# A change to a kernel

A Trainium2 kernel in Tile for eight cores. Each change is traced through the code before it is run; then its result is given, and at the end why.

## The reference

~~~python
import numpy as np
import jax
import jax.numpy as jnp
def _softmax(x, axis=-1):
    return jax.nn.softmax(x, axis=axis)
def _gelu(x):
    return jax.nn.gelu(x, approximate=True)
def _silu(x):
    return jax.nn.silu(x)
def _sigmoid(x):
    return jax.nn.sigmoid(x)
def _layernorm(x, axis=-1, eps=1e-05):
    m = jnp.mean(x, axis=axis, keepdims=True)
    v = jnp.var(x, axis=axis, keepdims=True)
    return (x - m) / jnp.sqrt(v + eps)
def _scatter_add(tgt, idx, src, axis=0):
    return tgt.at[idx].add(src)
def _segment_sum(src, seg, n):
    return jax.ops.segment_sum(src, seg, n)
kernel_name = 'mk_macaron_d1_jaxref_r4_7e7b45'
def setup_float32(seed: int=0):
    np.random.seed(seed)
    _w = jnp.asarray
    def _L0_attn_setup():
        import jax, jax.numpy as jnp
        import numpy as np
        DT = 0.01
        DAMP_MIN = 0.0005
        BATCH, SEQ, D_IN, N_STATE = (16, 512, 256, 128)
        key = jax.random.key(0)
        k1, k2, k3, k4, k5 = jax.random.split(key, 5)
        u = jax.random.normal(k1, (BATCH, SEQ, D_IN), jnp.float32)
        A_real = jnp.minimum(jax.random.normal(k2, (N_STATE,), jnp.float32) * 0.1 - DAMP_MIN, -DAMP_MIN)
        A_imag = jax.random.normal(k3, (N_STATE,), jnp.float32)
        B = jax.random.normal(k4, (N_STATE, D_IN), jnp.float32) * 0.02
        C = jax.random.normal(k5, (D_IN, N_STATE), jnp.float32) * 0.02
        return {'u': u, 'A_real': A_real, 'A_imag': A_imag, 'B': B, 'C': C}
    _L0_attn_in = _L0_attn_setup()
    def _L0_ffn_setup():
        import jax, jax.numpy as jnp
        import numpy as np
        B, S, D, E, F = (2, 512, 256, 8, 1024)
        key = jax.random.key(0)
        ks = jax.random.split(key, 4)
        return {'hidden_states': jax.random.normal(ks[0], (B, S, D), dtype=jnp.float32), 'Wr': jax.random.normal(ks[1], (D, E), dtype=jnp.float32) * (1.0 / np.sqrt(D)), 'W1': jax.random.normal(ks[2], (E, D, F), dtype=jnp.float32) * (1.0 / np.sqrt(D)), 'b1': jnp.zeros((E, F), dtype=jnp.float32), 'W2': jax.random.normal(ks[3], (E, F, D), dtype=jnp.float32) * (1.0 / np.sqrt(F)), 'b2': jnp.zeros((E, D), dtype=jnp.float32)}
    _L0_ffn_in = _L0_ffn_setup()
    _d = {'L0_attn_u': _L0_attn_in['u'], 'L0_attn_A_real': _L0_attn_in['A_real'], 'L0_attn_A_imag': _L0_attn_in['A_imag'], 'L0_attn_B': _L0_attn_in['B'], 'L0_attn_C': _L0_attn_in['C'], 'L0_ffn_Wr': _L0_ffn_in['Wr'], 'L0_ffn_W1': _L0_ffn_in['W1'], 'L0_ffn_b1': _L0_ffn_in['b1'], 'L0_ffn_W2': _L0_ffn_in['W2'], 'L0_ffn_b2': _L0_ffn_in['b2']}
    _x0 = _d['L0_attn_u']
    _d['L0_attn_u'] = jax.random.normal(jax.random.fold_in(jax.random.key(0), 1), (1, 4096, 256), dtype=_x0.dtype)
    del _x0
    return _d
def reference_float32(L0_attn_u, L0_attn_A_real, L0_attn_A_imag, L0_attn_B, L0_attn_C, L0_ffn_Wr, L0_ffn_W1, L0_ffn_b1, L0_ffn_W2, L0_ffn_b2):
    def _L0_attn_ref(u, A_real, A_imag, B, C):
        import jax, jax.numpy as jnp
        import numpy as np
        DT = 0.01
        DAMP_MIN = 0.0005
        BATCH, SEQ, D_IN, N_STATE = (16, 512, 256, 128)
        dt = jnp.float32(DT)
        a = (A_real + 1j * A_imag).astype(jnp.complex64)
        denom = 1.0 - dt / 2 * a
        a_disc = (1.0 + dt / 2 * a) / denom
        B_disc = jnp.sqrt(dt) * B.astype(jnp.complex64) / denom[:, None]
        Bu = jnp.einsum('btd,nd->tbn', u, B_disc)
        def step(h, bu_t):
            h = a_disc * h + bu_t
            return (h, h)
        h0 = jnp.zeros((u.shape[0], a.shape[0]), jnp.complex64)
        _, hs = jax.lax.scan(step, h0, Bu)
        y = jnp.einsum('tbn,dn->btd', hs.real, C)
        return y
    def _L0_ffn_ref(hidden_states, Wr, W1, b1, W2, b2):
        import jax, jax.numpy as jnp
        import numpy as np
        B, S, D, E, F = (2, 512, 256, 8, 1024)
        b, s, d = hidden_states.shape
        e = Wr.shape[1]
        x = hidden_states.reshape(b * s, d)
        router_logits = x @ Wr
        router_probs = jax.nn.softmax(router_logits, axis=-1)
        expert_idx = jnp.argmax(router_probs, axis=-1)
        p_max = jnp.max(router_probs, axis=-1, keepdims=True)
        def expert_mlp(w1, bb1, w2, bb2):
            h = jax.nn.gelu(x @ w1 + bb1, approximate=False)
            return h @ w2 + bb2
        outs = jax.vmap(expert_mlp)(W1, b1, W2, b2)
        onehot = jax.nn.one_hot(expert_idx, e, dtype=x.dtype)
        next_states = jnp.einsum('te,etd->td', onehot, outs)
        out = p_max * next_states
        return out.reshape(b, s, d)
    x = L0_attn_u
    x = x + 0.5 * _L0_ffn_ref(_layernorm(x, axis=-1), L0_ffn_Wr, L0_ffn_W1, L0_ffn_b1, L0_ffn_W2, L0_ffn_b2)
    x = x + _L0_attn_ref(_layernorm(x, axis=-1), L0_attn_A_real, L0_attn_A_imag, L0_attn_B, L0_attn_C)
    x = x + 0.5 * _L0_ffn_ref(_layernorm(x, axis=-1), L0_ffn_Wr, L0_ffn_W1, L0_ffn_b1, L0_ffn_W2, L0_ffn_b2)
    return x
_drawn_inputs = setup_float32
def setup_float32(seed=0):
    import zlib
    import numpy as np
    out = dict(_drawn_inputs(seed))
    spreads = {'L0_ffn_b1': (0.0, 0.279), 'L0_ffn_b2': (0.0, 0.1)}
    factors = {}
    for name, (base, spread) in spreads.items():
        noise = np.random.default_rng([zlib.crc32(name.encode()), seed]).standard_normal(out[name].shape)
        drawn = base * np.exp(spread * noise) if base else spread * noise
        out[name] = jnp.asarray(drawn.astype(out[name].dtype))
    for name, factor in factors.items():
        out[name] = (out[name] * factor).astype(out[name].dtype)
    return out
def setup_inputs():
    return {k: jnp.asarray(v).astype(jnp.bfloat16) for k, v in setup_float32(0).items()}
def reference(**inputs):
    out = reference_float32(**{k: v.astype(jnp.float32) for k, v in inputs.items()})
    return jax.tree.map(lambda v: v.astype(jnp.bfloat16), out)
~~~

## The kernel

This version passes the check below. Parts that the changes do not touch are left out, as marked.

~~~python
import math
from concourse import mybir
import concourse.bass as bass
from concourse.libnrt import PhysicalAddress, get_dma_mask_from_physical, logical_to_physical_core_id
F32 = mybir.dt.float32
BF16 = mybir.dt.bfloat16
F16 = mybir.dt.float16
ALU = mybir.AluOpType
ACTF = mybir.ActivationFunctionType
AX = mybir.AxisListType
E = 8
CAP = 64
def input_shard_spec():
    return {"L0_attn_u": (None, ("core_a", "core_b", "hbm"), None)}
class K:
    def __init__(self, tc, ins, outs, const, work, psum):
        self.tc, self.nc, self.ins, self.outs = tc, tc.nc, ins, outs
        self.c, self.w, self.ps = const, work, psum
    def bank(self, name, shape=None, dtype=F32, tag="h"):
        shape = shape or [128, 512]
        return self.ps.tile(shape, dtype, name=name, tag=tag)
    def loads(self):
        nc, c, ins = self.nc, self.c, self.ins
        self.x = c.tile([128, 4, 256], BF16, name="x")
        xin = ins["L0_attn_u"][0].rearrange("(p j) d -> p j d", j=4)
        for h in range(2):
            nc.sync.dma_start(out=self.x[:, 2 * h:2 * h + 2], in_=xin[:, 2 * h:2 * h + 2])
        self.wr = c.tile([128, 2, 8], BF16, name="wr")
        nc.scalar.dma_start(out=self.wr[:], in_=ins["L0_ffn_Wr"].rearrange("(k p) e -> p k e", p=128))
        self.bmat = c.tile([128, 256], BF16, name="bmat")
        self.cmat = c.tile([128, 2, 128], BF16, name="cmat")
        self.b1r = c.tile([64, 128], BF16, name="b1r")
        self.ari = c.tile([128, 2], BF16, name="ari")
        self.w1 = c.tile([128, 8, 2, 1024], BF16, name="w1")
        self.w2 = c.tile([128, 8, 8, 256], BF16, name="w2")
        self.b2 = c.tile([8, 256], BF16, name="b2")
        w1 = lambda e: nc.sync.dma_start(out=self.w1[:, e], in_=ins["L0_ffn_W1"][e].rearrange("(k p) f -> p k f", p=128))
        w1(0)
        for e in range(E):
            if e < E - 1:
                w1(e + 1)
            nc.sync.dma_start(out=self.w2[:, e], in_=ins["L0_ffn_W2"][e].rearrange("(k p) d -> p k d", p=128))
            if e == 0:
                nc.sync.dma_start(out=self.ari[:, 0:1], in_=ins["L0_attn_A_real"].rearrange("(n o) -> n o", o=1))
                nc.sync.dma_start(out=self.ari[:, 1:2], in_=ins["L0_attn_A_imag"].rearrange("(n o) -> n o", o=1))
                nc.sync.dma_start(out=self.b1r[:], in_=ins["L0_ffn_b1"].rearrange("e (k p) -> (e k) p", p=128))
            if e == 3:
                nc.sync.dma_start(out=self.b2[:], in_=ins["L0_ffn_b2"][:, :])
                nc.sync.dma_start(out=self.bmat[:], in_=ins["L0_attn_B"][:, :])
                nc.sync.dma_start(out=self.cmat[:], in_=ins["L0_attn_C"].rearrange("(k p) n -> p k n", p=128))
    def consts(self):
        nc, c = self.nc, self.c
        warm = c.tile([128, 1], F32, name="warm")
        nc.vector.memset(warm[:], 0.0)
        nc.scalar.activation(out=warm[:], in_=warm[:], func=ACTF.Gelu)
        self.ident = c.tile([128, 128], BF16, name="ident")
        nc.gpsimd.memset(self.ident[:], 1.0)
        nc.gpsimd.affine_select(out=self.ident[:], in_=self.ident[:], compare_op=ALU.is_equal, fill=0.0,
                                base=0, pattern=[[-1, 128]], channel_multiplier=1)
        self.ltri = c.tile([128, 128], BF16, name="ltri")
        nc.gpsimd.memset(self.ltri[:], 1.0)
        nc.gpsimd.affine_select(out=self.ltri[:], in_=self.ltri[:], compare_op=ALU.is_gt, fill=0.0,
                                base=0, pattern=[[1, 128]], channel_multiplier=-1)
        self.ones = c.tile([128, 128], BF16, name="ones")
        nc.vector.memset(self.ones[:], 1.0)
        self.idle = c.tile([128, 512], BF16, name="idle")
        nc.vector.memset(self.idle[:], 0.0)
        self.ones16 = c.tile([128, 64], F16, name="ones16")
        nc.vector.memset(self.ones16[:], 1.0)
        self.iota = c.tile([128, 512], F16, name="iota")
        nc.gpsimd.iota(self.iota[:], pattern=[[256, 8], [1, 64]], base=0, channel_multiplier=0,
                       allow_small_or_imprecise_dtypes=True)
        self.e256 = c.tile([1, 4, 8], BF16, name="e256")
        nc.gpsimd.iota(self.e256[:], pattern=[[0, 4], [256, 8]], base=0, channel_multiplier=0,
                       allow_small_or_imprecise_dtypes=True)
        self.rev = c.tile([128, 8], F32, name="rev")
        nc.gpsimd.iota(self.rev[:], pattern=[[-1, 8]], base=8, channel_multiplier=0,
                       allow_small_or_imprecise_dtypes=True)
        self.full = c.tile([128, 8], F32, name="full")
        nc.gpsimd.iota(self.full[:], pattern=[[256, 8]], base=CAP, channel_multiplier=0,
                       allow_small_or_imprecise_dtypes=True)
        self.up8 = c.tile([1, 8], F32, name="up8")
        nc.gpsimd.iota(self.up8[:], pattern=[[1, 8]], base=1, channel_multiplier=0,
                       allow_small_or_imprecise_dtypes=True)
        self.dn8 = c.tile([1, 8], F32, name="dn8")
        nc.gpsimd.iota(self.dn8[:], pattern=[[1, 8]], base=-8, channel_multiplier=0,
                       allow_small_or_imprecise_dtypes=True)
        self.ptsc = c.tile([128, 8], F32, name="ptsc")
        for s in range(2):
            nc.gpsimd.iota(self.ptsc[64 * s:64 * s + 64, :], pattern=[[256, 8]], base=0, channel_multiplier=1,
                           allow_small_or_imprecise_dtypes=True)
        self.mhalf = c.tile([128, 4], F32, name="mhalf")
        nc.gpsimd.memset(self.mhalf[:], -0.5)
    def warm(self, n):
        for _ in range(n):
            t = self.bank("idle_out")
            self.nc.tensor.matmul(t[:], lhsT=self.ones[:], rhs=self.idle[:], start=True, stop=True)
    def consts2(self):
        nc, c = self.nc, self.c
        bps = self.bank("bps", [128, 64], BF16)
        nc.tensor.transpose(bps[:], self.b1r[:], self.ident[0:64, 0:64])
        self.b1 = c.tile([128, 8, 8], F32, name="b1")
        nc.vector.tensor_copy(out=self.b1[:].rearrange("p e k -> p (e k)"), in_=bps[:])
    def consts3(self):
        nc, c = self.nc, self.c
        self.bt = c.tile([128, 2, 128], BF16, name="bt")
        self.ct = c.tile([128, 266], BF16, name="ct")
        tp = self.bank("tpb", [128, 2, 2, 128], BF16, tag="m")
        for k in range(2):
            nc.tensor.transpose(tp[:, 0, k], self.bmat[:, k * 128:(k + 1) * 128], self.ident[:])
            nc.tensor.transpose(tp[:, 1, k], self.cmat[:, k, :], self.ident[:])
        nc.scalar.copy(out=self.bt[:], in_=tp[:, 0])
        nc.scalar.copy(out=self.ct[:, 0:256].rearrange("p (k d) -> p k d", k=2), in_=tp[:, 1])
    def consts4(self):
        nc = self.nc
        cw = self.bank("cw", [128, 10], tag="m")
        for i in range(4):
            nc.tensor.matmul(cw[:], lhsT=self.cmat[:, i % 2, :], rhs=self.wrh[:, i // 2, i % 2, :], start=(i == 0), stop=(i == 3))
        nc.scalar.copy(out=self.ct[:, 256:266], in_=cw[:])
    def tables(self):
        nc, c = self.nc, self.c
        g = nc.gpsimd
        TT = lambda o, a, b, op: g.tensor_tensor(out=o, in0=a, in1=b, op=op)
        t = lambda n, *w: c.tile([128, *(w or (1,))], F32, name=n)
        cneg1, chalf = t("cneg1"), t("chalf")
        g.memset(cneg1[:], -1.0)
        g.memset(chalf[:], 0.5)
        z = t("z", 2)
        g.tensor_scalar(out=z[:], in0=self.ari[:], scalar1=0.005, scalar2=0.0, op0=ALU.mult, op1=ALU.add)
        zr, zi = z[:, 0:1], z[:, 1:2]
        mp, sq, den, rden = t("mp", 2), t("sq", 2), t("den"), t("rden")
        g.tensor_scalar(out=mp[:, 0:1], in0=zr, scalar1=-1.0, scalar2=1.0, op0=ALU.mult, op1=ALU.add)
        g.tensor_scalar(out=mp[:, 1:2], in0=zr, scalar1=1.0, scalar2=1.0, op0=ALU.mult, op1=ALU.add)
        omz, opz = mp[:, 0:1], mp[:, 1:2]
        TT(sq[:, 0:1], omz, omz, ALU.mult)
        TT(sq[:, 1:2], zi, zi, ALU.mult)
        TT(den[:], sq[:, 0:1], sq[:, 1:2], ALU.add)
        TT(rden[:], den[:], cneg1[:], ALU.pow)
        self.tab = (z, mp, sq, rden, cneg1, chalf)
    def tables_a(self):
        nc, c = self.nc, self.c
        g = nc.gpsimd
        TT = lambda o, a, b, op: g.tensor_tensor(out=o, in0=a, in1=b, op=op)
        t = lambda n, *w: c.tile([128, *(w or (1,))], F32, name=n)
        z, mp, sq, rden, cneg1, chalf = self.tab
        zi, omz, opz = z[:, 1:2], mp[:, 0:1], mp[:, 1:2]
        a, be, tmp = t("a", 2), t("be", 2), t("tmp", 2)
        TT(tmp[:, 0:1], opz, omz, ALU.mult)
        TT(tmp[:, 0:1], tmp[:, 0:1], sq[:, 1:2], ALU.subtract)
        TT(tmp[:, 1:2], zi, zi, ALU.add)
        TT(a[:], tmp[:], rden[:].to_broadcast([128, 2]), ALU.mult)
        TT(be[:, 0:1], omz, rden[:], ALU.mult)
        TT(be[:, 1:2], zi, rden[:], ALU.mult)
        g.tensor_scalar(out=be[:], in0=be[:], scalar1=0.1, scalar2=0.0, op0=ALU.mult, op1=ALU.add)
        self.nbi = t("nbi")
        g.tensor_scalar(out=self.nbi[:], in0=be[:, 1:2], scalar1=-1.0, scalar2=0.0, op0=ALU.mult, op1=ALU.add)
        self.be = be
        a2, r2, self.r, rr = t("a2", 2), t("r2"), t("r"), t("rr")
        TT(a2[:], a[:], a[:], ALU.mult)
        TT(r2[:], a2[:, 0:1], a2[:, 1:2], ALU.add)
        g.tensor_scalar(out=r2[:], in0=r2[:], scalar1=1e-30, scalar2=0.0, op0=ALU.max, op1=ALU.add)
        TT(self.r[:], r2[:], chalf[:], ALU.pow)
        TT(rr[:], self.r[:], cneg1[:], ALU.pow)
        self.a, self.rr = a, rr
    def cmul(self, eng, out, x, p, L, s=""):
        t = lambda n, *w: self.c.tile([128, *w], F32, name=n + s, tag=n + s)
        s1, s2 = t("s1", 2, 256), t("s2", 2, 256)
        eng.tensor_tensor(out=s1[:, :, 0:L], in0=x, in1=p[:, 0:1].to_broadcast([128, 2, L]), op=ALU.mult)
        eng.tensor_tensor(out=s2[:, :, 0:L], in0=x[:, ::-1], in1=p[:, 1:2].to_broadcast([128, 2, L]), op=ALU.mult)
        eng.tensor_tensor(out=out[:, 0], in0=s1[:, 0, 0:L], in1=s2[:, 0, 0:L], op=ALU.subtract)
        eng.tensor_tensor(out=out[:, 1], in0=s1[:, 1, 0:L], in1=s2[:, 1, 0:L], op=ALU.add)
    def tables_b(self):
        nc, c = self.nc, self.c
        g = nc.gpsimd
        TT = lambda o, a, b, op: g.tensor_tensor(out=o, in0=a, in1=b, op=op)
        t = lambda n, *w: c.tile([128, *(w or (1,))], F32, name=n)
        self.u, self.rt = t("u", 2, 513), t("rt", 513)
        u, rt = self.u, self.rt
        g.memset(u[:, 0, 0:1], 1.0)
        g.memset(u[:, 1, 0:1], 0.0)
        g.memset(rt[:, 0:1], 1.0)
        TT(u[:, :, 1], self.a[:], self.rr[:].to_broadcast([128, 2]), ALU.mult)
        g.tensor_copy(out=rt[:, 1:2], in_=self.r[:])
        L = 1
        while L < 256:
            lo, hi = slice(1, L + 1), slice(L + 1, 2 * L + 1)
            self.cmul(g, u[:, :, hi], u[:, :, lo], u[:, :, L:L + 1], L)
            TT(rt[:, hi], rt[:, lo], rt[:, L:L + 1].to_broadcast([128, L]), ALU.mult)
            L *= 2
    def tables_v(self):
        nc, u, rt = self.nc, self.u, self.rt
        lo, hi = slice(1, 257), slice(257, 513)
        m = self.c.tile([128, 2, 256], F32, name="um")
        pr, pi = u[:, 0, 256:257], u[:, 1, 256:257]
        nc.scalar.activation(out=m[:, 0], in_=u[:, 1, lo], func=ACTF.Copy, scale=pi)
        nc.scalar.activation(out=m[:, 1], in_=u[:, 1, lo], func=ACTF.Copy, scale=pr)
        nc.scalar.activation(out=rt[:, hi], in_=rt[:, lo], func=ACTF.Copy, scale=rt[:, 256:257])
        self.um = m
    def tables_v2(self):
        nc, u, m = self.nc, self.u, self.um
        lo, hi = slice(1, 257), slice(257, 513)
        pr, pi = u[:, 0, 256:257], u[:, 1, 256:257]
        nc.vector.scalar_tensor_tensor(out=u[:, 0, hi], in0=u[:, 0, lo], scalar=pr, in1=m[:, 0], op0=ALU.mult, op1=ALU.subtract)
        nc.vector.scalar_tensor_tensor(out=u[:, 1, hi], in0=u[:, 0, lo], scalar=pi, in1=m[:, 1], op0=ALU.mult, op1=ALU.add)
    def tables_c(self):
        u, rt, c = self.u, self.rt, self.c
        TT = lambda o, a, b, op: self.nc.gpsimd.tensor_tensor(out=o, in0=a, in1=b, op=op)
        rev = lambda ap: ap[:, ::-1].rearrange("n (p j) -> n j p", j=4)
        self.atv = c.tile([128, 2, 4, 128], BF16, name="atv")
        for i in range(2):
            TT(self.atv[:, i], rev(u[:, i, 0:512]), rev(rt[:, 0:512]), ALU.mult)
    def tables_d(self):
        nc, c = self.nc, self.c
        g = nc.gpsimd
        TT = lambda o, a, b, op: g.tensor_tensor(out=o, in0=a, in1=b, op=op)
        t = lambda n, *w: c.tile([128, *(w or (1,))], F32, name=n)
# ... lines 217 to 229 left out
    def tables_e(self):
        nc, c = self.nc, self.c
        g = nc.gpsimd
        cr = self.cr
        t = lambda n, *w: c.tile([128, *(w or (1,))], F32, name=n)
# ... lines 235 to 242 left out
    def tables_late(self):
        nc, c = self.nc, self.c
        self.ub = c.tile([128, 2, 512], F16, name="ub")
        self.ubt = c.tile([128, 2, 512], F32, name="ubt")
        ui = self.u[:, 1, 0:512]
        nc.scalar.activation(out=self.ubt[:, 0], in_=ui, func=ACTF.Copy, scale=self.nbi[:])
        nc.scalar.activation(out=self.ubt[:, 1], in_=ui, func=ACTF.Copy, scale=self.be[:, 0:1])
    def tables_ub(self):
        for i in range(2):
            self.nc.vector.scalar_tensor_tensor(out=self.ub[:, i], in0=self.u[:, 0, 0:512], scalar=self.be[:, i:i + 1], in1=self.ubt[:, i],
                                                op0=ALU.mult, op1=ALU.add)
    def tables_kt(self):
        nc = self.nc
        self.kt = self.c.tile([128, 2, 4, 128], BF16, name="kt")
        tp = self.bank("tpk", [128, 2, 4, 128], BF16, tag="m")
        for i in range(2):
            for j in range(4):
                nc.tensor.transpose(tp[:, i, j], self.atv[:, i, j], self.ident[:])
        nc.scalar.copy(out=self.kt[:], in_=tp[:])
    def rstd_of(self, var, s, n):
        g = self.nc.gpsimd
        rstd = self.w.tile([128, n], F32, name=f"rstd{s}")
        ve = self.w.tile([128, n], F32, name=f"ve{s}")
        g.tensor_scalar(out=ve[:], in0=var, scalar1=1e-5, scalar2=0.0, op0=ALU.add, op1=ALU.add)
        g.tensor_tensor(out=rstd[:], in0=ve[:], in1=self.mhalf[:, 0:n], op=ALU.pow)
        return rstd
    def xj(self, j):
        return self.acc[j // 2][:, j % 2]
    def add_x(self):
        nc = self.nc
        self.acc = [self.bank(f"acc{h}", [128, 2, 256], tag=f"acc{h}") for h in range(2)]
        for j in range(4):
            nc.tensor.matmul(self.xj(j), lhsT=self.ident[:], rhs=self.x[:, j], start=(j % 2 == 0), stop=False, skip_group_check=True)
    def first_logits(self):
        nc, c, V = self.nc, self.c, self.nc.vector
        xt = self.w.tile([128, 2, 2, 2, 128], BF16, name="xtr1")
        sps = self.bank("sps", [128, 8], tag="m")
# ... lines 280 to 288 left out
        st = self.w.tile([128, 2, 6], F32, name="str")
        var = self.var1 = self.w.tile([128, 4, 2], F32, name="var1")
        ssum = c.tile([128, 8], F32, name="ssum")
        wrc = c.tile([128, 2, 10], F32, name="wrc")
        self.wrh = c.tile([128, 2, 2, 10], BF16, name="wrh")
# ... lines 294 to 303 left out
        self.ident16 = c.tile([128, 128], F16, name="ident16")
# ... lines 305 to 310 left out
    def ffn(self, lps, s, hook, mid):
        nc, w = self.nc, self.w
        V = nc.vector
        b3 = lambda ap: ap.unsqueeze(2).to_broadcast([128, 4, 8])
        be_ = lambda ap: ap.unsqueeze(1).to_broadcast([128, 4, 8])
        t8 = lambda n, dt=F32: w.tile([128, 4, 8], dt, name=f"{n}{s}")
        t4 = lambda n: w.tile([128, 4], F32, name=f"{n}{s}")
        src = self.xj if s == 2 else (lambda j: self.x[:, j])
        nm = w.tile([128, 4, 2], F32, name=f"nm{s}")
        var = self.var1 if s == 1 else w.tile([128, 4, 2], F32, name=f"var{s}")
# ... lines 321 to 331 left out
        mx = t4("mx")
        V.tensor_reduce(out=mx[:], in_=lg, axis=AX.X, op=ALU.max)
        d, oh = t8("d"), t8("oh", BF16)
        V.tensor_tensor(out=d[:], in0=lg, in1=b3(mx[:]), op=ALU.subtract)
        key, km = t8("key"), t4("km")
        V.scalar_tensor_tensor(out=key[:], in0=d[:], scalar=0.0, in1=be_(self.rev[:]), op0=ALU.is_ge, op1=ALU.mult)
        V.tensor_reduce(out=km[:], in_=key[:], axis=AX.X, op=ALU.max)
        V.tensor_tensor(out=oh[:], in0=key[:], in1=b3(km[:]), op=ALU.is_equal)
        pps = self.bank(f"pps{s}", [128, 4, 8], tag="y")
# ... lines 341 to 348 left out
        if s == 2:
            st = w.tile([128, 2, 6], F32, name=f"stf{s}")
# ... lines 351 to 354 left out
        V.tensor_tensor(out=pe[:], in0=pps[:], in1=oh[:], op=ALU.mult)
        V.tensor_reduce(out=col[:], in_=pe[:], axis=AX.X, op=ALU.add)
        junk = w.tile([128, 256], BF16, name=f"junk{s}")
        for j in (2, 3):
# ... lines 359 to 364 left out
        xc = w.tile([128, 4, 256], BF16, name=f"xc{s}")
        for j in [2 * h + i for h in hs for i in range(2)]:
            nc.scalar.activation(out=xc[:, j], in_=src(j), func=ACTF.Identity, bias=nm[:, j, 0:1])
        P = w.tile([128, 4, 512], F16, name=f"P{s}", tag="P")
        xg = w.tile([128, 2, 8, 2, 64], BF16, name=f"xg{s}", tag="xg")
        gps = {}
        for h in hs:
            for j in (2 * h, 2 * h + 1):
                V.tensor_scalar(out=P[:, j], in0=self.iota[:], scalar1=col[:, j:j + 1], scalar2=rstd[h][:, j % 2:j % 2 + 1], op0=ALU.is_equal, op1=ALU.mult)
            gp = [self.bank(f"gps{s}{h}{q}", [128, 2, 256]) for q in range(2)]
            gps[h] = gp
# ... lines 376 to 392 left out
        PT = w.tile([128, 8, 256], BF16, name=f"PT{s}", tag="PT")
        oht = w.tile([8, 4, 128], BF16, name=f"oht{s}")
        ctb = w.tile([128, 2, 256], F16, name=f"ctb{s}")
        nc.scalar.activation(out=th[:], in_=th[:], func=ACTF.Tanh, scale=0.5)
        ctp = self.bank(f"ctp{s}", [128, 2, 2, 128], tag="m")
        dgs = [[w.tile([128, 128], F16, name=f"dg{s}{i}{j}") for j in range(4)] for i in range(2)]
        ohp = t8("ohp", BF16)
        def weights0(j):
            nc.scalar.activation(out=dgs[0][j][:], in_=self.ident16[:], func=ACTF.Copy, scale=col[:, j:j + 1])
        def weights1():
            V.tensor_scalar(out=num[:], in0=th[:], scalar1=1.0, scalar2=None, op0=ALU.add)
            V.tensor_scalar(out=dn[:], in0=th[:], scalar1=-1.0, scalar2=1.0, op0=ALU.mult, op1=ALU.add)
            V.reciprocal(out=dn[:], in_=dn[:])
            V.tensor_tensor(out=num[:], in0=num[:], in1=dn[:], op=ALU.mult)
        def weights2():
            V.tensor_reduce(out=p05[:], in_=num[:], axis=AX.X, op=ALU.add)
            V.tensor_scalar(out=p05[:], in0=p05[:], scalar1=2.0, scalar2=None, op0=ALU.mult)
            V.reciprocal(out=p05[:], in_=p05[:])
            V.tensor_tensor(out=ohp[:], in0=oh[:], in1=b3(p05[:]), op=ALU.mult)
        def weights2b():
            for j in range(4):
                V.tensor_scalar(out=dgs[1][j][:], in0=self.ident16[:], scalar1=p05[:, j:j + 1], scalar2=None, op0=ALU.mult)
        def weights3():
            for i in range(2):
                for j in range(4):
                    h = j // 2
                    nc.tensor.matmul(ctp[64 * h:64 * h + 64, i, j % 2], lhsT=self.ones16[:], rhs=dgs[i][j][:], start=True, stop=True)
            nc.scalar.copy(out=ctb[:].rearrange("p i t -> p (i t)"), in_=ctp[:].rearrange("p i j t -> p (i j t)"))
        def weights4():
            otp = self.bank(f"otp{s}", [8, 4, 128], BF16, tag="m")
            for j in range(4):
                nc.tensor.transpose(otp[:, j], ohp[:, j], self.ident[:])
            nc.scalar.copy(out=oht[:], in_=otp[:])
        ysb = w.tile([128, 8, 256], BF16, name=f"ysb{s}", tag="ysb")
        hts = {}
        def slots(e):
            V.scalar_tensor_tensor(out=PT[:, e], in0=ctb[:, 0], scalar=self.ptsc[:, e:e + 1], in1=ctb[:, 1], op0=ALU.is_equal, op1=ALU.mult)
        def up(e):
            hb = w.tile([128, 8, 128], BF16, name=f"hb{s}{e}", tag="hb")
            ht = w.tile([128, 8, 128], BF16, name=f"ht{s}{e}", tag="ht")
# ... lines 433 to 443 left out
        def down(e):
            ht = hts.pop(e)
            yp = self.bank(f"yp{s}{e}", [128, 256], tag="y")
            for f in range(8):
                nc.tensor.matmul(yp[:], lhsT=ht[:, f], rhs=self.w2[:, e, f], start=(f == 0), stop=(f == 7))
            nc.scalar.copy(out=ysb[:, e], in_=yp[:])
        def back(e, hs):
            for j in range(2):
                for h in hs:
                    nc.tensor.matmul(self.acc[h][:, j], lhsT=PT[64 * h:64 * h + 64, e, j * 128:(j + 1) * 128],
                                     rhs=ysb[64 * h:64 * h + 64, e], start=False, stop=(e == 7), skip_group_check=True)
        cnt = w.tile([1, 2, 2, 8], F32, name=f"cnt{s}")
        flag = w.tile([1, 2], mybir.dt.int32, name=f"flag{s}")
        def spilled():
            fps = self.bank(f"fps{s}", [1, 32], tag="m")
            nc.tensor.matmul(fps[:], lhsT=self.ones[:, 0:1], rhs=oh[:].rearrange("p j e -> p (j e)"), start=True, stop=True)
            nc.scalar.copy(out=cnt[:].rearrange("o h j e -> o (h j e)"), in_=fps[:])
        def spilled2():
            top = w.tile([1, 8], F32, name=f"top{s}")
            last = w.tile([1, 2, 8], F32, name=f"last{s}")
            V.tensor_tensor(out=cnt[:, :, 0], in0=cnt[:, :, 0], in1=cnt[:, :, 1], op=ALU.add)
            V.tensor_tensor(out=top[:], in0=cnt[:, 0, 0], in1=cnt[:, 1, 0], op=ALU.max)
            V.scalar_tensor_tensor(out=last[:, 0], in0=top[:], scalar=float(CAP), in1=self.up8[:], op0=ALU.is_gt, op1=ALU.mult)
            V.scalar_tensor_tensor(out=last[:, 1], in0=top[:], scalar=float(CAP), in1=self.dn8[:], op0=ALU.is_gt, op1=ALU.mult)
            V.tensor_reduce(out=flag[:, 0:1], in_=last[:, 0], axis=AX.X, op=ALU.max)
            V.tensor_reduce(out=flag[:, 1:2], in_=last[:, 1], axis=AX.X, op=ALU.min)
            return top
        for e in range(E):
            up(e)
            if e >= 1:
                down(e - 1)
            if e == 1:
                weights1()
                spilled()
            if e in (1, 2):
                weights0(2 * e - 2)
                weights0(2 * e - 1)
            if e == 2:
                weights2()
            if e == 3:
                weights2b()
                top = spilled2()
            if e == 4:
                weights3()
            if e == 6:
                weights4()
            for q in {5: (0, 1, 2), 6: (3,), 7: (4, 5, 6, 7)}.get(e, ()):
                slots(q)
            hook(e)
        for e in range(6):
            back(e, (0, 1))
        self.spill(s, flag, top, pe, col, p05, xc, rstd)
        for j in range(4):
            nc.tensor.matmul(self.xj(j), lhsT=oht[:, j], rhs=self.b2[:], start=False, stop=False, skip_group_check=True)
        down(7)
        hook(8)
        for h in range(2):
            back(6, (h,))
            back(7, (h,))
    def spill(self, s, flag, top, pe, col, p05, xc, rstd):
        nc, w, tc = self.nc, self.w, self.tc
        n = nc.values_load(flag[:, 0:1], min_val=0, max_val=8)
        with tc.If(n > 0, preferred_fallthrough_block=False):
            self.spill_slots(s, flag, n, col, p05, xc, rstd)
            self.spill_all(s, top, pe, p05, xc, rstd)
    def spill_slots(self, s, flag, n, col, p05, xc, rstd):
        nc, w, tc, V = self.nc, self.w, self.tc, self.nc.vector
        low = w.tile([1, 1], mybir.dt.int32, name=f"low{s}", tag="low")
        V.tensor_scalar(out=low[:], in0=flag[:, 1:2], scalar1=1.0, scalar2=8.0, op0=ALU.mult, op1=ALU.add)
        first = nc.values_load(low[:], min_val=0, max_val=7)
        with tc.For_i(first, n) as e:
            one = bass.ds(e, 1)
            cm = w.tile([128, 4], F32, name=f"spc{s}", tag="spc")
            V.tensor_tensor(out=cm[:], in0=col[:], in1=self.full[:, one].to_broadcast([128, 4]), op=ALU.subtract)
            P = w.tile([128, 2, 4, 64], F16, name=f"spP{s}", tag="spP")
            for j in range(4):
                V.tensor_scalar(out=P[:, 0, j], in0=self.iota[:, 0:64], scalar1=cm[:, j:j + 1], scalar2=rstd[j // 2][:, j % 2:j % 2 + 1],
                                op0=ALU.is_equal, op1=ALU.mult)
            gp = self.bank(f"spg{s}", [128, 2, 2, 64])
            for k in range(2):
                for j in range(4):
                    nc.tensor.matmul(gp[:, k, j // 2], lhsT=xc[:, j, k * 128:(k + 1) * 128], rhs=P[:, 0, j], start=(j % 2 == 0), stop=(j % 2 == 1))
            xg = w.tile([128, 2, 128], BF16, name=f"spg{s}", tag="spg")
            nc.scalar.copy(out=xg[:], in_=gp[:].rearrange("p k h r -> p k (h r)"))
            for j in range(4):
                V.tensor_scalar(out=P[:, 1, j], in0=self.iota[:, 0:64], scalar1=cm[:, j:j + 1], scalar2=p05[:, j:j + 1],
                                op0=ALU.is_equal, op1=ALU.mult)
            hb = w.tile([128, 8, 128], BF16, name=f"sphb{s}", tag="sphb")
            ht = w.tile([128, 8, 128], BF16, name=f"spht{s}", tag="spht")
            for q in range(2):
                hp = self.bank(f"spu{s}{q}", [128, 4, 128])
                for f in range(4 * q, 4 * q + 4):
                    for k in range(2):
                        nc.tensor.matmul(hp[:, f - 4 * q], lhsT=self.w1[:, one, k, f * 128:(f + 1) * 128].rearrange("p o f -> p (o f)"),
                                         rhs=xg[:, k], start=(k == 0), stop=(k == 1))
                V.tensor_tensor(out=hb[:, 4 * q:4 * q + 4], in0=hp[:],
                                in1=self.b1[:, one, 4 * q:4 * q + 4].rearrange("p o f -> p (o f)").unsqueeze(2).to_broadcast([128, 4, 128]), op=ALU.add)
                nc.scalar.activation(out=ht[:, 4 * q:4 * q + 4], in_=hb[:, 4 * q:4 * q + 4], func=ACTF.Gelu)
            tp = self.bank(f"spt{s}", [128, 2, 128])
            for j in range(4):
                h = j // 2
                nc.tensor.matmul(tp[64 * h:64 * h + 64, j % 2], lhsT=P[:, 1, j], rhs=self.ident16[:], start=True, stop=True)
            PT = w.tile([128, 2, 128], BF16, name=f"spPT{s}", tag="spPT")
            V.tensor_copy(out=PT[:], in_=tp[:])
            yp = self.bank(f"spy{s}", [128, 256])
            for f in range(8):
                nc.tensor.matmul(yp[:], lhsT=ht[:, f], rhs=self.w2[:, one, f].rearrange("p o d -> p (o d)"), start=(f == 0), stop=(f == 7))
            yo = w.tile([128, 256], BF16, name=f"spo{s}", tag="spo")
            V.tensor_copy(out=yo[:], in_=yp[:])
            for j in range(2):
                for h in range(2):
                    nc.tensor.matmul(self.acc[h][:, j], lhsT=PT[64 * h:64 * h + 64, j], rhs=yo[64 * h:64 * h + 64],
                                     start=False, stop=False, skip_group_check=True)
    def spill_all(self, s, top, pe, p05, xc, rstd):
        nc, w, tc = self.nc, self.w, self.tc
        ends = w.tile([1, 2, 8], F32, name=f"spe{s}", tag="spe")
        endi = w.tile([1, 2], mybir.dt.int32, name=f"spi{s}", tag="spi")
        for i, r in enumerate((self.up8[:], self.rev[0:1])):
            nc.vector.scalar_tensor_tensor(out=ends[:, i], in0=top[:], scalar=2.0 * CAP, in1=r, op0=ALU.is_gt, op1=ALU.mult)
        nc.vector.tensor_reduce(out=ends[:, :, 0], in_=ends[:], axis=AX.X, op=ALU.max)
        nc.vector.tensor_copy(out=endi[:, 0:1], in_=ends[:, 0, 0:1])
        nc.vector.tensor_scalar(out=endi[:, 1:2], in0=ends[:, 1, 0:1], scalar1=-1.0, scalar2=8.0, op0=ALU.mult, op1=ALU.add)
        n = nc.values_load(endi[:, 0:1], min_val=0, max_val=8)
        with tc.If(n > 0, preferred_fallthrough_block=False):
            first = nc.values_load(endi[:, 1:2], min_val=0, max_val=7)
            over = w.tile([128, 4, 8], F32, name=f"spv{s}", tag="spv")
            lim = w.tile([128, 8], F32, name=f"spl{s}", tag="spl")
            nc.vector.tensor_scalar(out=lim[:], in0=self.full[:], scalar1=float(CAP), scalar2=None, op0=ALU.add)
            nc.vector.tensor_tensor(out=over[:], in0=pe[:], in1=lim[:].unsqueeze(1).to_broadcast([128, 4, 8]), op=ALU.is_ge)
            wt = w.tile([128, 4, 8], F32, name=f"spw{s}", tag="spw")
            nc.vector.tensor_tensor(out=wt[:], in0=over[:], in1=p05[:].unsqueeze(2).to_broadcast([128, 4, 8]), op=ALU.mult)
            xn = w.tile([128, 4, 256], BF16, name=f"spx{s}", tag="spx")
            for j in range(4):
                nc.vector.tensor_scalar(out=xn[:, j], in0=xc[:, j], scalar1=rstd[j // 2][:, j % 2:j % 2 + 1], scalar2=None, op0=ALU.mult)
            xt = w.tile([128, 2, 4, 128], BF16, name=f"spt{s}", tag="spt")
            for k in range(2):
                tp = self.bank(f"spp{s}{k}", [128, 4, 128], BF16)
                for j in range(4):
                    nc.tensor.transpose(tp[:, j], xn[:, j, k * 128:(k + 1) * 128], self.ident[:])
                nc.vector.tensor_copy(out=xt[:, k], in_=tp[:])
            with tc.For_i(first, n) as e:
                one = bass.ds(e, 1)
                ht = w.tile([128, 8, 512], BF16, name=f"sph{s}", tag="sph")
                bs = w.tile([128, 8], F32, name=f"spb{s}", tag="spb")
                nc.vector.tensor_copy(out=bs[:].unsqueeze(1), in_=self.b1[:, one])
                ws = w.tile([128, 4], F32, name=f"sps{s}", tag="sps")
                nc.vector.tensor_copy(out=ws[:].unsqueeze(2), in_=wt[:, :, one])
                for f in range(8):
                    hp = self.bank(f"spq{s}{f}")
                    for k in range(2):
                        nc.tensor.matmul(hp[:], lhsT=self.w1[:, one, k, f * 128:(f + 1) * 128].rearrange("p o f -> p (o f)"),
                                         rhs=xt[:, k].rearrange("d j p -> d (j p)"), start=(k == 0), stop=(k == 1))
                    nc.scalar.activation(out=ht[:, f], in_=hp[:], func=ACTF.Gelu, bias=bs[:, f:f + 1])
                for j in range(4):
                    yp = self.bank(f"spy{s}{j}", [128, 256])
                    for f in range(8):
                        nc.tensor.matmul(yp[:], lhsT=ht[:, f, j * 128:(j + 1) * 128], rhs=self.w2[:, one, f].rearrange("p o d -> p (o d)"),
                                         start=(f == 0), stop=(f == 7))
                    yo = w.tile([128, 256], BF16, name=f"spo{s}{j}", tag="spo")
                    nc.vector.tensor_scalar(out=yo[:], in0=yp[:], scalar1=ws[:, j:j + 1], scalar2=None, op0=ALU.mult)
                    nc.tensor.matmul(self.xj(j), lhsT=self.ident[:], rhs=yo[:], start=False, stop=False, skip_group_check=True)
    def ssm(self):
        nc, w, tc, g = self.nc, self.w, self.tc, self.nc.gpsimd
        V = nc.vector
        s0, i0 = self.rstd, self.irstd
        xc = w.tile([128, 4, 256], F16, name="xcs")
        st = w.tile([128, 4, 6], F32, name="sts")
        pair = lambda n, *a: [w.tile([128, 2, *a], F32, name=f"{n}{h}") for h in range(2)]
        mv, nb, ve, rstd, ratio = pair("mv", 2), pair("nbs"), pair("ves"), pair("rstds"), pair("ratio")
        sd = w.tile([128, 4], F32, name="sds")
        self.lx = w.tile([128, 4, 8], F32, name="lx")
        self.lxm = w.tile([128, 4, 2], F32, name="lxm")
        for h in range(2):
            for j in range(2):
                V.bn_stats(out=st[:, 2 * h + j], in_=self.xj(2 * h + j))
            for j in range(2):
                V.bn_aggr(out=mv[h][:, j], in_=st[:, 2 * h + j])
            V.tensor_scalar(out=ve[h][:], in0=mv[h][:, :, 1], scalar1=1e-5, scalar2=None, op0=ALU.add)
            V.scalar_tensor_tensor(out=nb[h][:], in0=mv[h][:, :, 0], scalar=-1.0, in1=s0[h][:], op0=ALU.mult, op1=ALU.mult)
            g.tensor_tensor(out=rstd[h][:], in0=ve[h][:], in1=self.mhalf[:, 0:2], op=ALU.pow)
            if h == 0:
                g.tensor_tensor(out=ratio[h][:], in0=rstd[h][:], in1=i0[h][:], op=ALU.mult)
        for j in range(4):
            nc.scalar.activation(out=xc[:, j], in_=self.xj(j), func=ACTF.Identity, bias=nb[j // 2][:, j % 2:j % 2 + 1], scale=s0[j // 2][:, j % 2:j % 2 + 1])
        for h in range(2):
            g.tensor_tensor(out=sd[:, 2 * h:2 * h + 2], in0=ve[h][:], in1=rstd[h][:], op=ALU.mult)
        dg = [w.tile([128, 128], F16, name=f"dgs{j}") for j in range(4)]
        kts = [w.tile([128, 2, 128], F16, name=f"kts{j}") for j in range(4)]
        for h in range(2):
            if h:
                V.tensor_tensor(out=ratio[h][:], in0=rstd[h][:], in1=i0[h][:], op=ALU.mult)
            for o, i in ((dg, lambda j: self.ident16[:]), (kts, lambda j: self.kt[:, :, j]))[::1 - 2 * h]:
                for j in (2 * h, 2 * h + 1):
                    V.tensor_scalar(out=o[j][:], in0=i(j), scalar1=ratio[h][:, j % 2:j % 2 + 1], scalar2=None, op0=ALU.mult)
        self.warm(6)
        gp = self.bank("gp", [128, 2, 256], tag="y")
        tx = [self.bank(f"txs{k}", [128, 4, 128]) for k in range(2)]
        xt = w.tile([128, 2, 4, 128], F16, name="xts")
        def G(j):
            for i in range(2):
                nc.tensor.matmul(gp[:, i], lhsT=kts[j][:, i], rhs=xc[:, j], start=(j == 0 and i == 0), stop=(j == 3), skip_group_check=True)
        def T(j):
            for k in range(2):
                nc.tensor.matmul(tx[k][:, j], lhsT=xc[:, j, k * 128:(k + 1) * 128], rhs=dg[j][:], start=True, stop=True)
        T(0)
        T(1)
        for k in range(2):
            nc.scalar.copy(out=xt[:, k, 0:2], in_=tx[k][:, 0:2])
        G(0)
        G(1)
        G(2)
        G(3)
        T(2)
        T(3)
        for k in range(2):
            nc.scalar.copy(out=xt[:, k, 2:4], in_=tx[k][:, 2:4])
        es = w.tile([128, 2], F32, name="es")
        ej = w.tile([128, 256], F32, name="ej")
        for i in range(2):
            V.scalar_tensor_tensor(out=ej[:], in0=gp[:, i], scalar=1.0, in1=self.bmat[:], op0=ALU.mult, op1=ALU.mult,
                                   accum_out=es[:, i:i + 1])
        wps = [self.bank(f"wp{i}", [128, 4, 128]) for i in range(2)]
        for wp in wps:
            for k in range(2):
                nc.tensor.matmul(wp[:].rearrange("n j p -> n (j p)"), lhsT=self.bt[:, k], rhs=xt[:, k].rearrange("d j p -> d (j p)"),
                                 start=(k == 0), stop=(k == 1))
        lps = self.bank("lps2", [128, 2, 4, 10], tag="m")
        for j in range(4):
            for n, (q, k) in enumerate((q, k) for q in range(2) for k in range(2)):
                nc.tensor.matmul(lps[:, 0, j], lhsT=xt[:, k, j], rhs=self.wrh[:, q, k], start=(j == 0 and n == 0), stop=(n == 3), skip_group_check=True)
        every = w.tile([128, 8, 2], F32, name="every")
        with tc.collective(replica_groups=[list(range(8))], shared_outs=[every[:]], sems=1) as cc:
            (recv,) = cc.sems
            cc.remote_dma_broadcast_einops(every[:], es[:], remote_sem=recv, repeat="R p f -> S p R f")
            cc.wait_inc(recv, 16, acquire=[every[:]])
        tv = lambda ap: ap.rearrange("n (p j) -> n p j", j=4)
        hc = w.tile([128, 2, 512], BF16, name="hc")
        v = [w.tile([128, 512], F32, name=f"v{i}") for i in range(2)]
        gs = [w.tile([128, 512], BF16, name=f"g{i}") for i in range(2)]
        wsb = w.tile([128, 4, 128], F32, name="wsb")
# ... lines 684 to 689 left out
        hin = w.tile([128, 2], F32, name="hin")
        hj = w.tile([128, 16], F32, name="hj")
# ... lines 692 to 705 left out
    def finish(self):
        nc, tc = self.nc, self.tc
        res = self.c.tile([128, 2, 2, 256], BF16, name="res")
        groups = [((1,), (h,)) for h in range(2)] + [((r, r + 1), (h,)) for h in range(2) for r in (4, 2, 6)]
        every = [self.c.tile([128, len(rs), len(hs), 2, 256], BF16, name=f"allout{q}") for q, (rs, hs) in enumerate(groups)]
        out = self.outs[0][0].rearrange("(r p h j) d -> p r h (j d)", r=8, p=128, h=2)
        nc.scalar.copy(out=res[:, 0], in_=self.acc[0][:])
        nc.vector.tensor_copy(out=res[:, 1], in_=self.acc[1][:])
        with tc.collective(replica_groups=[list(range(8))], shared_outs=[t[:] for t in every], sems=len(groups)) as cc:
            for arm in tc.SwitchCoreId([mybir.EngineType.Pool], n=128):
# ... lines 716 to 736 left out
def kernel(tc, ins, outs):
    with tc.sbuf_pool(name="const", bufs=1) as const, tc.sbuf_pool(name="work", bufs=1) as work, \
            tc.psum_pool(name="psum", bufs=1) as psum:
        orig = work.tile
        def wtile(shape, dtype, name=None, tag=None):
            return orig(shape, dtype, name=name, tag=tag or name, bufs={"hb": 2, "ht": 3}.get(tag, 1))
        class W: tile = staticmethod(wtile)
        porig = psum.tile
        def ptile(shape, dtype, name=None, tag=None):
            return porig(shape, dtype, name=name, tag=tag, bufs={"h": 4}.get(tag, 1))
        class PS: tile = staticmethod(ptile)
        k = K(tc, ins, outs, const, W, PS)
        k.spid = tc.nc.sync.partition_id()
        k.pid = tc.nc.gpsimd.partition_id()
        k.loads()
        k.consts()
        ET = mybir.EngineType
        def hook(e):
# ... lines 755 to 765 left out
            if e == 7:
                k.tables_late()
                k.irstd = [k.w.tile([128, 2], F32, name=f"irstd{h}") for h in range(2)]
                for h in range(2):
                    tc.nc.vector.reciprocal(out=k.irstd[h][:], in_=k.rstd[h][:])
                k.tables_ub()
            if e == 8:
                k.tables_kt()
        def mid():
            k.tables()
            k.tables_a()
            k.tables_b()
# ... lines 778 to 786 left out
~~~

## The check

Each version is built for the chip and then run in the instruction-level simulator with its race detector on. The run must end, and the outputs must be finite and agree with the reference within bounds. A version can fail by a data race, a semaphore race, a deadlock, NaN or inf, wrong values, a read of memory that it has not written, or a refusal by the build. The simulator fills memory that was never written with NaN and refuses most reads of bytes that still belong to an earlier tile. Tile gives a tile its slot at its first write; tiles of one tag take their slots in the order in which the code first writes them, while other ready work may be reordered; a deadlock over slots is found when the kernel is built.

## Change 1, to the kernel above

~~~diff
--- before.py
+++ after.py
@@ -9,7 +9,7 @@
 ACTF = mybir.ActivationFunctionType
 AX = mybir.AxisListType
 E = 8
-CAP = 64
+CAP = 32
 def input_shard_spec():
     return {"L0_attn_u": (None, ("core_a", "core_b", "hbm"), None)}
 class K:
@@ -70,6 +70,8 @@
         self.iota = c.tile([128, 512], F16, name="iota")
         nc.gpsimd.iota(self.iota[:], pattern=[[256, 8], [1, 64]], base=0, channel_multiplier=0,
                        allow_small_or_imprecise_dtypes=True)
+        for e in range(8):
+            nc.gpsimd.memset(self.iota[:, e * 64 + 32:e * 64 + 64], -1.0)
         self.e256 = c.tile([1, 4, 8], BF16, name="e256")
         nc.gpsimd.iota(self.e256[:], pattern=[[0, 4], [256, 8]], base=0, channel_multiplier=0,
                        allow_small_or_imprecise_dtypes=True)
@@ -89,6 +91,9 @@
         for s in range(2):
             nc.gpsimd.iota(self.ptsc[64 * s:64 * s + 64, :], pattern=[[256, 8]], base=0, channel_multiplier=1,
                            allow_small_or_imprecise_dtypes=True)
+        for s in range(2):
+            q = self.ptsc[64 * s:64 * s + 64, :]
+            nc.gpsimd.affine_select(out=q, in_=q, compare_op=ALU.is_gt, fill=-1.0, base=32, pattern=[[0, 8]], channel_multiplier=-1)
         self.mhalf = c.tile([128, 4], F32, name="mhalf")
         nc.gpsimd.memset(self.mhalf[:], -0.5)
     def warm(self, n):
@@ -560,9 +565,10 @@
         endi = w.tile([1, 2], mybir.dt.int32, name=f"spi{s}", tag="spi")
         for i, r in enumerate((self.up8[:], self.rev[0:1])):
             nc.vector.scalar_tensor_tensor(out=ends[:, i], in0=top[:], scalar=2.0 * CAP, in1=r, op0=ALU.is_gt, op1=ALU.mult)
-        nc.vector.tensor_reduce(out=ends[:, :, 0], in_=ends[:], axis=AX.X, op=ALU.max)
-        nc.vector.tensor_copy(out=endi[:, 0:1], in_=ends[:, 0, 0:1])
-        nc.vector.tensor_scalar(out=endi[:, 1:2], in0=ends[:, 1, 0:1], scalar1=-1.0, scalar2=8.0, op0=ALU.mult, op1=ALU.add)
+        endf = w.tile([1, 2], F32, name=f"spj{s}", tag="spj")
+        nc.vector.tensor_reduce(out=endf[:], in_=ends[:], axis=AX.X, op=ALU.max)
+        nc.vector.tensor_copy(out=endi[:, 0:1], in_=endf[:, 0:1])
+        nc.vector.tensor_scalar(out=endi[:, 1:2], in0=endf[:, 1:2], scalar1=-1.0, scalar2=8.0, op0=ALU.mult, op1=ALU.add)
         n = nc.values_load(endi[:, 0:1], min_val=0, max_val=8)
         with tc.If(n > 0, preferred_fallthrough_block=False):
             first = nc.values_load(endi[:, 1:2], min_val=0, max_val=7)
~~~

### Trace

1. The diff, hunk by hunk.
   - `CAP = 32` replaces 64. It feeds `self.full` (iota base), the two `float(CAP)` thresholds in `spilled2`, and `2.0 * CAP` and `lim` in `spill_all`.
   - `consts`: eight GpSimd memsets of -1.0 on `self.iota[:, e*64+32 : e*64+64]`, F16, 128 partitions.
   - `consts`: two in-place `affine_select` calls on `self.ptsc`, partitions 0-63 and 64-127, fill -1.0.
   - `spill_all`: new tile `endf` [1, 2] F32, tag `spj`. The reduce goes to `endf` instead of `ends[:, :, 0]`, and two later reads move to it. No PSUM bank or hand-written semaphore changes.

2. The memsets on `iota`. `pattern=[[256, 8], [1, 64]]` gives column e*64+r the value 256e+r. After the memsets, e=0 keeps 0..31 in columns 0-31 and has -1 in columns 32-63. For e=3, columns 192-223 hold 768..799 and 224-255 hold -1. For e=7, columns 448-479 hold 1792..1823 and 480-511 hold -1. The largest column is 511, so all stay inside the tile, and -1 is exact in F16. The operand is SBUF on GpSimd, which is legal. The iota and the memsets touch the same partitions on each Q7 core, and Tile tracks the write-after-write on this tile. This hunk has no ordering fault.

3. The `ptsc` selects. The condition is 32 - p > 0. With p counted from the start of the slice, rows 0..31 keep 256e+p and rows 32..63 become -1. Would p instead be the absolute partition for the slice at 64? The iota on that same slice with `channel_multiplier=1` and `base=0` has to yield 0..63 for the s=1 half to match ranks, so GpSimd's iota counts from the slice. The Trainium skill does not say this for `affine_select`. Counting from the slice is the reading that fits, and the verdict below does not depend on it. The operands are SBUF F32, in place, and each core owns its own 16 partitions.

4. The main gather: `P[:, j]` is `iota == col`, scaled by rstd. `col` is the row sum of `pe = pps * oh`. The lines that fill `pps` are left out. `ltri` keeps 1 where column > partition, a strict prefix, and `iota` starts each expert at 256e, so `col` = 256e + rank with rank from 0, per half of 256 tokens. Can `col` equal -1? It is never negative, so the -1 columns match nothing here. Ranks 0..31 are gathered, while rank 32 and above go nowhere in this pass.

5. The main scatter: `slots(e)` compares `ctb[:, 0]`, a row of `col` values, with `ptsc[:, e]`. Rows 32..63 hold -1, and `col` is at least 0, so `PT` is 0 there. The matching `ysb` rows hold the MLP of a zero input, finite, times zero. Values up to 2047 are exact in F16. The main path is consistent for ranks below 32.

6. Is the spill taken? Each half has 2 x 128 = 256 tokens over 8 experts, with a mean of exactly 32. `top` is the larger count of the two halves. `top > 32` fails for every expert only if all 16 counts are exactly 32. With routing by argmax of random logits this does not happen in practice, so `flag[:, 0:1]` is positive and `tc.If(n > 0)` is entered. An example: if only expert 2 overflows, `up8` gives 3, `dn8` gives -6, and `low` = 2, so the loop runs e = 2 alone. `first` stays within 0..7.

7. `spill_slots` with the changed table. `cm = col - full[:, e]` = 256e + rank - (256e + 32) = rank - 32 for tokens of expert e. The comparison uses `in0=self.iota[:, 0:64]`, which now holds 0..31 followed by thirty-two copies of -1.
   - Rank 32: cm = 0, column 0 matches, one slot. Correct.
   - Rank 47: cm = 15, column 15. Correct.
   - Rank 63: cm = 31, column 31. Correct.
   - Rank 64: cm = 32, no column, left to `spill_all`, whose `lim` = 256e + 64. Correct.
   - Rank 31: cm = -1. Columns 32 to 63 all match.

8. Does anything mask the rank 31 match? `P[:, 0, j]` is only multiplied by rstd, so the token is gathered into 32 slots of `xg`. `P[:, 1, j]` uses the same comparison, multiplied by `p05`, and `tp` transposes it into `PT`, giving rows 32..63 of the half the weight p05 in this token's column. `ptsc` is not used here. `yo` rows 32..63 then each hold the token's expert output, and the accumulating matmul into `self.acc[h]` sums all of them. The token already received its contribution through the main path at rank 31 (slot 31 in `iota` and `ptsc`), so it ends with 33 contributions instead of one. In the earlier table columns 0..63 held 0..63, and cm = -1 matched none.

9. Does such a token exist? An expert in the loop with more than 32 tokens in a half necessarily has rank 31 in that half, so every overflowing half gives one corrupted token. An expert between `first` and `n` with exactly 32 adds another. The excess is 32 times 0.5 * p_max * MLP output, far above rounding. It is finite. It enters `ssm` through `self.xj`, and the second `ffn` spills again likewise.

10. `spill_all`: `endf` is written by the reduce over `ends` [1, 2, 8] along X, giving [1, 2], before both its reads. The reads `endf[:, 0:1]` and `endf[:, 1:2]` are the old `ends[:, 0, 0:1]` and `ends[:, 1, 0:1]`. The reduce no longer overwrites its own input. `endf` has its own tag in `work` and takes 8 bytes of data per partition. With no expert above 64, n = 0 and the inner branch is skipped, so `endi[:, 1:2]` = 8 is never loaded against `max_val=7`. This closes by the `tc.If(n > 0` line.

11. Spill resources: the `h` tag has 4 buffers and the loop body first-writes `spg`, `spu0`, `spu1`, `spt`, `spy` in code order; `spg` is read by its copy before `spy` needs the slot. No cycle shows. Parts of `hook`, `ssm` and `finish` are left out and do not enter this argument.

12. Weighing: nothing printed points to a refusal, a race or an unwritten read ahead of the comparison. The -1 filler in `iota` is safe against `col` but collides with `cm`, which reaches -1 at rank CAP - 1, and the lower capacity makes the spill loop run practically on every core. The forecast is finite outputs with some tokens carrying their expert contribution 33 times, beyond the bounds.

Verdict before the run: it gives wrong values (chance of passing: 3 in 100).

### Result

The version gave wrong values.

~~~text
AssertionError: relative error 6.985989e-01 > 2e-2
assert 0.698598923542598 < 0.02
~~~

## Trying a fix

Steps 7 and 8 found it: the relative error 6.985989e-01 comes from rank 31, whose `cm` of -1 meets 32 filler columns of `iota`. The filler must lie outside the values of both `col` and `cm`; `ptsc` meets only `col`, so its -1 stays.

~~~diff
--- before.py
+++ after.py
@@ -72,5 +72,5 @@
                        allow_small_or_imprecise_dtypes=True)
         for e in range(8):
-            nc.gpsimd.memset(self.iota[:, e * 64 + 32:e * 64 + 64], -1.0)
+            nc.gpsimd.memset(self.iota[:, e * 64 + 32:e * 64 + 64], -4096.0)
         self.e256 = c.tile([1, 4, 8], BF16, name="e256")
         nc.gpsimd.iota(self.e256[:], pattern=[[0, 4], [256, 8]], base=0, channel_multiplier=0,
~~~

`col` lies in 0..2047 and `cm` in -1824..2015, so neither equals -4096, a power of two exact in F16. Rank 31 then counts once and ranks 32 to 63 keep one column each. No tile, access or order changes. A smaller error may still be hidden: the second `ptsc` select must count from partition 64, and left-out lines might use `iota` otherwise. Both seem unlikely. Chance of passing: 88 in 100.

The patched version passed the check.

The run confirms that -4096.0 in the filler columns brings the outputs within bounds; the patched version was not run on a chip. The patch cures the fault and gives up nothing: the capacity of 32 and the spill path stay. The printed lines show no other place to mend. The pass does not show whether the inner branch of `spill_all` was entered, so its loop is not proven.

## Why change 1 failed

The rule is that an `ALU.is_equal` filler must equal none of the values that a reader compares with it, unless the match is masked later, and it comes from the code alone. Before the change, columns 0 to 63 of `self.iota` held 0 to 63, so a negative `cm` met nothing. A chip would compute the same wrong sums (not run there).

The trace in hindsight. The forecast was right, and by the real cause. Steps 7, 8 and 9 decided it, and their arithmetic holds: 32 extra contributions plus one, 33 in all. One detail of step 8 is false: it says the token already has its main-path contribution when the spill runs, but `back` for experts 6 and 7 comes after `self.spill` in the code; the total of 33 is the same in either order. Step 4 rested partly on left-out lines for `pps`, and step 3 on a reading of how `affine_select` counts partitions. The patched version keeps that select and its -1.0 fill unchanged and passes, which settles that doubt for the simulator. The `endf` reduce of step 10 is unchanged there too. Step 11's slot doubt is settled, since the build produced a running program.

To carry over. When a shared comparison table gets a filler value, list every reader of the table and all the values that each compares with it; a filler that one reader's values (`col`) never equal may be a value of another's (`cm`).
